# A change to a kernel

A Trainium2 kernel in Tile for eight cores. Each change is traced through the code before it is run; then its result is given, and at the end why.

## The inputs

From the reference program:

~~~python
kernel_name = 'mk_conv_preact_d1_conv_nchw384_f7a290'
_drawn_inputs = setup_float32
def setup_float32(seed: int = 0):
    np.random.seed(seed)
    _w = jnp.asarray
    def _rec_inputs():
        import jax
        import jax.numpy as jnp
        _gk = jax.random.key(0)
        x = 7.572e-06 + 1 * jax.random.normal(jax.random.fold_in(_gk, 1), (32, 384, 28, 28), jnp.float32)
        return x
    x = _rec_inputs()
    def _L0_conv_setup():
        import jax, jax.numpy as jnp
        import numpy as np
        B, C, H, W = (32, 384, 28, 28)
        E, HID, K = (4, 384, 2)
        key = jax.random.key(0)
        ks = jax.random.split(key, 5)
        x = jax.random.normal(ks[0], (B, C, H, W), jnp.float32)
        gate_w = jax.random.normal(ks[1], (C, E), jnp.float32) * 0.02
        gate_b = jnp.zeros((E,), jnp.float32)
        w1 = jax.random.normal(ks[2], (E, HID, C), jnp.float32) * 0.02
        b1 = jnp.zeros((E, HID), jnp.float32)
        w2 = jax.random.normal(ks[3], (E, C, HID), jnp.float32) * 0.02
        b2 = jnp.zeros((E, C), jnp.float32)
        return {'x': x, 'gate_w': gate_w, 'gate_b': gate_b, 'w1': w1, 'b1': b1, 'w2': w2, 'b2': b2}
    _L0_conv_all = _L0_conv_setup()
    _L0_conv_in = {k: v for k, v in _L0_conv_all.items() if k in ('gate_w', 'gate_b', 'w1', 'b1', 'w2', 'b2', )}
    del _L0_conv_all
    return {
        "x": x,
        "L0_conv_gate_w": _L0_conv_in["gate_w"],
        "L0_conv_gate_b": _L0_conv_in["gate_b"],
        "L0_conv_w1": _L0_conv_in["w1"],
        "L0_conv_b1": _L0_conv_in["b1"],
        "L0_conv_w2": _L0_conv_in["w2"],
        "L0_conv_b2": _L0_conv_in["b2"],
    }
def setup_float32(seed=0):
    import zlib
    import numpy as np
    out = dict(_drawn_inputs(seed))
    spreads = {'L0_conv_gate_b': (0.0, 0.1), 'L0_conv_b1': (0.0, 0.1), 'L0_conv_b2': (0.0, 0.1)}
    factors = {}
    for name, (base, spread) in spreads.items():
        noise = np.random.default_rng([zlib.crc32(name.encode()), seed]).standard_normal(out[name].shape)
        drawn = base * np.exp(spread * noise) if base else spread * noise
        out[name] = jnp.asarray(drawn.astype(out[name].dtype))
    for name, factor in factors.items():
        out[name] = (out[name] * factor).astype(out[name].dtype)
    return out
def setup_inputs():
    return {k: jnp.asarray(v).astype(jnp.bfloat16) for k, v in setup_float32(0).items()}
~~~

## The kernel

This version passes the check below.

~~~python
from contextlib import ExitStack
from concourse import mybir
from concourse.libnrt import (
    PhysicalAddress,
    get_dma_mask_from_physical,
    logical_to_physical_core_id,
)
FP32 = mybir.dt.float32
BF16 = mybir.dt.bfloat16
ALU = mybir.AluOpType
ACTF = mybir.ActivationFunctionType
AX = mybir.AxisListType
ENG = mybir.EngineType
R = 8
BL = 4
C = 384
HW = 784
E = 4
KC = 3
NT = 8
N = 392
T = BL * HW
GT = 25
GROUP = 12
HO = C // 2
LAG = 4
SBT = 4
def input_shard_spec():
    return {
        "x": (("core_a", "core_b", "hbm"), None, None, None),
        "L0_conv_w2": (("core_a", "core_b"), "hbm", None),
    }
def kernel(tc, ins, outs):
    nc = tc.nc
    x = ins["x"]
    gw, gb = ins["L0_conv_gate_w"], ins["L0_conv_gate_b"]
    w1, b1 = ins["L0_conv_w1"], ins["L0_conv_b1"]
    w2, b2 = ins["L0_conv_w2"], ins["L0_conv_b2"]
    out = outs[0]
    groups = [list(range(R))]
    ND = NT - SBT
    recv = nc.dram_tensor("recv_buf", (ND, R - 1, 128, KC * N), BF16)
    wrow = nc.dram_tensor("wrow_buf", (GT, 128), BF16)
    with ExitStack() as st:
        cpool = st.enter_context(tc.sbuf_pool(name="const", bufs=1))
        wk = st.enter_context(tc.sbuf_pool(name="work", bufs=2))
        ps1 = st.enter_context(tc.psum_pool(name="ps1", bufs=3))
        ps2 = st.enter_context(tc.psum_pool(name="ps2", bufs=2))
        pst = st.enter_context(tc.psum_pool(name="pst", bufs=2))
        pss = st.enter_context(tc.psum_pool(name="pss", bufs=1))
        WP = KC * HO
        w2p = cpool.tile([128, WP], BF16, name="w2p")
        w2m = cpool.tile([128, E, KC, 128], BF16, name="w2m")
        w2T = cpool.tile([128, R * WP], BF16, name="w2T")
        every = cpool.tile([16, R, 8], FP32, name="every")
        mine = cpool.tile([16, 8], FP32, name="mine")
        land = cpool.tile([128, SBT * (R - 1) * KC * N], BF16, name="land")
        recvs = land[:].rearrange("p (s r f) -> p s r f", s=SBT, r=R - 1)
        ms = st.enter_context(tc.manual_schedule(engines={ENG.PE, ENG.Pool, ENG.DVE, ENG.Activation}))
        ident = cpool.tile([128, 128], BF16, name="ident")
        mt = cpool.tile([32, C], BF16, name="mt")
        nc.gpsimd.memset(mt[:], 1.0)
        nc.gpsimd.affine_select(out=mt[:], in_=mt[:], compare_op=ALU.is_ge, fill=0.0,
                                base=0, pattern=[[1, C]], channel_multiplier=-GROUP)
        nc.gpsimd.affine_select(out=mt[:], in_=mt[:], compare_op=ALU.is_ge, fill=0.0,
                                base=GROUP - 1, pattern=[[-1, C]], channel_multiplier=GROUP)
        nc.gpsimd.memset(ident[:], 0.0)
        nc.gpsimd.affine_select(out=ident[:], in_=ident[:], compare_op=ALU.not_equal, fill=1.0,
                                base=0, pattern=[[-1, 128]], channel_multiplier=1)
        xs = cpool.tile([128, NT, KC, N], BF16, name="xs")
        w1n = cpool.tile([128, E, KC, C], BF16, name="w1n")
        w2n = cpool.tile([128, 2, C], BF16, name="w2n")
        gwt = cpool.tile([128, KC, E], BF16, name="gwt")
        b1t = cpool.tile([128, E, KC], BF16, name="b1t")
        gbt = cpool.tile([128, E], BF16, name="gbt")
        b2t = cpool.tile([128, KC, E], BF16, name="b2t")
        xv = x[:, :, :, :].rearrange("b (k p) h w -> b p k (h w)", p=128)
        w1v = w1[:, :, :].rearrange("e (k p) c -> p e k c", p=128)
        def load_x(eng, b, k):
            eng.dma_start(out=xs[:, 2 * b:2 * b + 2, k, :], in_=xv[b, :, k].rearrange("p (t n) -> p t n", t=2))
        def load_w(eng, wn, wv, e):
            eng.dma_start(out=wn[:, e], in_=wv[:, e])
        for h in range(2):
            nc.sync.dma_start(out=xs[:, h, 0, :], in_=xv[0, :, 0, h * N:(h + 1) * N])
        load_x(nc.sync, 0, 1)
        load_x(nc.sync, 0, 2)
        load_w(nc.sync, w1n, w1v, 0)
        load_x(nc.sync, 1, 0)
        load_w(nc.sync, w1n, w1v, 1)
        nc.sync.dma_start(out=w2n[:, 0], in_=w2[0, :128])
        nc.sync.dma_start(out=w2n[:HO - 128, 1], in_=w2[0, 128:])
        load_x(nc.sync, 1, 1)
        load_w(nc.sync, w1n, w1v, 2)
        load_w(nc.sync, w1n, w1v, 3)
        nc.sync.dma_start(out=b1t[:], in_=b1[:, :].rearrange("e (k p) -> p e k", p=128))
        load_x(nc.sync, 1, 2)
        for k in range(KC):
            load_x(nc.sync, 2, k)
        for k in range(KC):
            load_x(nc.sync, 3, k)
        nc.sync.dma_start(out=gwt[:], in_=gw[:, :].rearrange("(k p) e -> p k e", p=128))
        nc.sync.dma_start(out=gbt[:], in_=gb[:].partition_broadcast(128))
        for k in range(KC):
            nc.sync.dma_start(out=b2t[:, k], in_=b2[:, k * 128:(k + 1) * 128].rearrange("e p -> p e"))
        xh = cpool.tile([128, KC, GT * 128], BF16, name="xh")
        rk = cpool.tile([128, GT, E], FP32, name="rk")
        for e in range(E):
            nc.gpsimd.memset(rk[:, :, e], float(E - 1 - e))
        nc.gpsimd.memset(rk[64:, GT - 1], 64.0)
        nc.gpsimd.memset(xh[:, :, T:], 0.0)
        ones = cpool.tile([128, 16], BF16, name="ones")
        ones32 = cpool.tile([1, 128], FP32, name="ones32")
        same = cpool.tile([128, KC, C], BF16, name="same")
        w1T = cpool.tile([128, E, KC, C], BF16, name="w1T")
        b1f = cpool.tile([128, E, KC], FP32, name="b1f")
        wbc = cpool.tile([128, T], BF16, name="wbc")
        H = N // 2
        rounds = [(i, 0, KC, 0, N) for i in range(LAG)] + [(i, k, k + 1, 0, N) for i in range(LAG, NT) for k in range(KC)]
        rounds[-1:] = [(NT - 1, KC - 1, KC, 0, H), (NT - 1, KC - 1, KC, H, N)]
        NS = len(rounds)
        cc = st.enter_context(tc.collective(replica_groups=groups, shared_outs=[every[:], recv[:, :, :, :], land[:], w2T[:]], sems=NS + 2))
        nhalf = cpool.tile([128, 2, KC], FP32, name="nhalf")
        nc.vector.memset(nhalf[:], -0.5)
        warm = cpool.tile([128, 512], BF16, name="warm")
        nc.vector.memset(warm[:], 0.0)
        nc.vector.memset(ones[:], 1.0)
        nc.vector.memset(ones32[:], 1.0)
        def keep_warm(n, cols=512):
            pz = ps2.tile([128, 512], FP32, name="p2")
            for _ in range(n):
                nc.tensor.matmul(pz[:, :cols], warm[:, :128], warm[:, :cols], start=True, stop=True)
        def make_same(k):
            pa = pst.tile([128, C], FP32, name="pt")
            nc.tensor.matmul(pa[:], mt[:, k * 128:(k + 1) * 128], mt[:], start=True, stop=True)
            nc.scalar.copy(out=same[:, k], in_=pa[:])
        st6 = cpool.tile([128, BL, KC, 2, 6], FP32, name="st6")
        mv = cpool.tile([128, BL, KC, 2], FP32, name="mv")
        msq = cpool.tile([128, BL, KC], FP32, name="msq")
        hl = cpool.tile([128, BL, KC, 2, 2], BF16, name="hl")
        gs = cpool.tile([128, BL, KC, 2], FP32, name="gs")
        mean = cpool.tile([128, BL, KC], FP32, name="mean")
        ex2 = cpool.tile([128, BL, KC], FP32, name="ex2")
        var = cpool.tile([128, BL, KC], FP32, name="var")
        rstd = cpool.tile([128, BL, KC], FP32, name="rstd")
        def bn(b, lo=0, hi=6):
            for j in range(lo, hi):
                k, h = divmod(j, 2)
                nc.vector.bn_stats(out=st6[:, b, k, h], in_=xs[:, 2 * b + h, k, :])
        def stat_pre(b0, b1_):
            for b in range(b0, b1_):
                for k in range(KC):
                    nc.vector.bn_aggr(out=mv[:, b, k], in_=st6[:, b, k])
            s = slice(b0, b1_)
            nc.vector.tensor_tensor(out=msq[:, s], in0=mv[:, s, :, 0], in1=mv[:, s, :, 0], op=ALU.mult)
            nc.vector.tensor_tensor(out=mv[:, s, :, 1], in0=mv[:, s, :, 1], in1=msq[:, s], op=ALU.add)
            nc.vector.tensor_copy(out=hl[:, s, :, 0], in_=mv[:, s])
            nc.vector.tensor_tensor(out=hl[:, s, :, 1], in0=mv[:, s], in1=hl[:, s, :, 0], op=ALU.subtract)
        def stat_mm(b0, b1_):
            n = b1_ - b0
            pg = pss.tile([128, KC, n, 2, 2], FP32, name="small")
            for j in range(KC):
                ks = [k for k in range(KC) if abs(k - j) <= 1]
                for k in ks:
                    nc.tensor.matmul(pg[:, j], same[:, k, j * 128:(j + 1) * 128], hl[:, b0:b1_, k],
                                     start=(k == ks[0]), stop=(k == ks[-1]))
            return pg
        def stat_post(b0, b1_, pg):
            s = slice(b0, b1_)
            gv = gs[:, s].rearrange("p b k f -> p k b f")
            with nc.allow_low_precision("sum of two terms"):
                nc.vector.tensor_reduce(out=gv, in_=pg[:].rearrange("p k b t f -> p k b f t"), axis=AX.X, op=ALU.add)
            nc.vector.scalar_tensor_tensor(out=msq[:, s], in0=gs[:, s, :, 0], scalar=1.0 / (GROUP * GROUP), in1=gs[:, s, :, 0],
                                           op0=ALU.mult, op1=ALU.mult)
            nc.vector.tensor_scalar(out=ex2[:, s], in0=gs[:, s, :, 1], scalar1=1.0 / GROUP, scalar2=1e-5,
                                    op0=ALU.mult, op1=ALU.add)
            nc.vector.tensor_tensor(out=var[:, s], in0=ex2[:, s], in1=msq[:, s], op=ALU.subtract)
            nc.gpsimd.tensor_tensor(out=rstd[:, s], in0=var[:, s], in1=nhalf[:, 0:b1_ - b0], op=ALU.pow)
            nc.vector.tensor_scalar(out=mean[:, s], in0=gs[:, s, :, 0], scalar1=1.0 / GROUP, scalar2=None, op0=ALU.mult)
        def norm(i):
            b = i // 2
            for k in range(KC):
                nc.vector.tensor_scalar(out=xh[:, k, i * N:(i + 1) * N], in0=xs[:, i, k, :],
                                        scalar1=mean[:, b, k:k + 1], scalar2=rstd[:, b, k:k + 1],
                                        op0=ALU.subtract, op1=ALU.mult)
        def norm2(b):
            for k in range(KC):
                nc.vector.tensor_scalar(out=xh[:, k, b * HW:(b + 1) * HW].rearrange("p (t n) -> p t n", t=2),
                                        in0=xs[:, 2 * b:2 * b + 2, k, :],
                                        scalar1=mean[:, b, k:k + 1], scalar2=rstd[:, b, k:k + 1],
                                        op0=ALU.subtract, op1=ALU.mult)
        def transposes(wn, wT, e, js=(0, 1, 2)):
            for j in js:
                pt = pst.tile([128, C], BF16, name="pt")
                for i in range(KC):
                    nc.tensor.transpose(pt[:, i * 128:(i + 1) * 128], wn[:, e, i, j * 128:(j + 1) * 128], ident[:])
                nc.scalar.copy(out=wT[:, e, j], in_=pt[:])
        def share_w2():
            pt = pst.tile([128, KC, HO], BF16, name="pt")
            for k in range(KC):
                for h, n in ((0, 128), (1, HO - 128)):
                    nc.tensor.transpose(pt[:, k, h * 128:h * 128 + n], w2n[:n, h, k * 128:(k + 1) * 128], ident[:n, :n])
            nc.scalar.copy(out=w2p[:], in_=pt[:].rearrange("p k o -> p (k o)"))
            inc = cc.remote_dma_broadcast_einops(w2T[:].rearrange("p (r f) -> p r f", r=R), w2p[:],
                                                 remote_sem=cc.sems[NS + 1], repeat="R p f -> S p R f")
            cc.wait_inc(cc.sems[NS + 1], inc, acquire=[w2T[:]])
        def join_w2(e):
            for a in range(2):
                nc.scalar.copy(out=w2m[:, e, :, a * 64:(a + 1) * 64],
                               in_=w2T[:, (2 * e + a) * WP:(2 * e + a + 1) * WP].rearrange("p (k o) -> p k o", k=KC)[:, :, 128 - 128 * a:192 - 128 * a])
        def w2_block(e, k, m):
            if m == 1:
                return w2m[:, e, k]
            at = 2 * e * WP + k * HO + m // 2 * (WP + 64)
            return w2T[:, at:at + 128]
        hd = {}
        def mm1(i, e, between=()):
            between = list(between)
            per = -(-len(between) // KC)
            if e == 0:
                hd[i] = wk.tile([128, E, KC, N], BF16, name="hdn", bufs=LAG)
            for m in range(KC):
                p = ps1.tile([128, N], FP32, name="p1")
                for k in range(KC):
                    nc.tensor.matmul(p[:], w1T[:, e, k, m * 128:(m + 1) * 128], xh[:, k, i * N:(i + 1) * N],
                                     start=(k == 0), stop=(k == KC - 1))
                nc.scalar.activation(out=hd[i][:, e, m], in_=p[:], func=ACTF.Relu, bias=b1f[:, e, m:m + 1], scale=1.0)
                for _ in range(min(per, len(between))):
                    transposes(*between.pop(0))
        gate_ps = []
        def gate_mm(t0, t1):
            if not gate_ps:
                gate_ps.append(pss.tile([128, GT, E], FP32, name="small"))
            for t in range(t0, t1):
                for k in range(KC):
                    nc.tensor.matmul(gate_ps[0][:, t], xh[:, k, t * 128:(t + 1) * 128], gwt[:, k], start=(k == 0), stop=(k == KC - 1))
        keep_warm(4)
        make_same(0)
        make_same(1)
        keep_warm(4)
        make_same(2)
        bn(0)
        stat_pre(0, 1)
        transposes(w1n, w1T, 0)
        keep_warm(2)
        pg = stat_mm(0, 1)
        bn(1, 0, 2)
        stat_post(0, 1, pg)
        bn(1, 2, 4)
        transposes(w1n, w1T, 1)
        keep_warm(1)
        share_w2()
        norm(0)
        nc.vector.tensor_copy(out=b1f[:], in_=b1t[:])
        norm(1)
        mm1(0, 0, [(w1n, w1T, 2, (j,)) for j in range(KC)])
        bn(1, 4, 6)
        stat_pre(1, 2)
        bn(2, 0, 2)
        mm1(0, 1, [(w1n, w1T, 3, (j,)) for j in range(KC)])
        pg = stat_mm(1, 2)
        stat_post(1, 2, pg)
        bn(2, 2, 4)
        norm2(1)
        mm1(0, 2)
        mm1(0, 3)
        bn(2, 4, 6)
        bn(3)
        stat_pre(2, 4)
        for i, e in [(i, e) for i in (1, 2) for e in range(E)][:-1]:
            mm1(i, e)
            if i == 2:
                join_w2(e)
            if (i, e) == (1, 2):
                pg = stat_mm(2, 4)
                stat_post(2, 4, pg)
                norm2(2)
                norm2(3)
            if (i, e) == (2, 0):
                gate_mm(0, GT)
        L = cpool.tile([128, GT, E], FP32, name="L")
        nc.vector.tensor_tensor(out=L[:], in0=gate_ps[0][:], in1=gbt[:].unsqueeze(1).to_broadcast([128, GT, E]), op=ALU.add)
        for d in range(1, E):
            g = cpool.tile([128, GT, E - d], FP32, name=f"g{d}")
            nc.vector.tensor_tensor(out=g[:], in0=L[:, :, :E - d], in1=L[:, :, d:], op=ALU.is_ge)
            nc.vector.tensor_tensor(out=rk[:, :, d:], in0=rk[:, :, d:], in1=g[:], op=ALU.add)
            nc.vector.tensor_tensor(out=rk[:, :, :E - d], in0=rk[:, :, :E - d], in1=g[:], op=ALU.subtract)
        oh = cpool.tile([128, 2, GT, E], FP32, name="oh")
        nc.vector.tensor_scalar(out=oh[:, 0], in0=rk[:], scalar1=0.0, scalar2=None, op0=ALU.is_equal)
        nc.vector.tensor_scalar(out=oh[:, 1], in0=rk[:], scalar1=1.0, scalar2=None, op0=ALU.is_equal)
        pres = cpool.tile([128, 2, E], BF16, name="pres")
        nc.vector.tensor_reduce(out=pres[:], in_=oh[:].rearrange("p k t e -> p k e t"), axis=AX.X, op=ALU.max)
        pcnt = pst.tile([128, 8], FP32, name="pt")
        nc.tensor.matmul(pcnt[:16], ones[:], pres[:].rearrange("p k e -> p (k e)"), start=True, stop=True)
        nc.vector.tensor_copy(out=mine[:], in_=pcnt[:16])
        mx = cpool.tile([128, GT], FP32, name="mx")
        nc.vector.tensor_reduce(out=mx[:], in_=L[:], axis=AX.X, op=ALU.max)
        nc.vector.tensor_tensor(out=L[:], in0=L[:], in1=mx[:].unsqueeze(2).to_broadcast([128, GT, E]), op=ALU.subtract)
        S = cpool.tile([128, GT, E], FP32, name="S")
        nc.scalar.activation(out=S[:], in_=L[:], func=ACTF.Exp)
        rs = cpool.tile([128, GT], FP32, name="rs")
        nc.vector.tensor_reduce(out=rs[:], in_=S[:], axis=AX.X, op=ALU.add)
        ohS = cpool.tile([128, GT, E], FP32, name="ohS")
        nc.vector.tensor_tensor(out=ohS[:], in0=oh[:, 1], in1=S[:], op=ALU.mult)
        nc.vector.reciprocal(out=rs[:], in_=rs[:])
        tv = cpool.tile([128, GT], FP32, name="tv")
        nc.vector.tensor_reduce(out=tv[:], in_=ohS[:], axis=AX.X, op=ALU.add)
        w0 = cpool.tile([128, GT], FP32, name="w0")
        nc.vector.scalar_tensor_tensor(out=w0[:], in0=tv[:], scalar=-1.0, in1=rs[:], op0=ALU.add, op1=ALU.mult)
        mm1(2, 3)
        join_w2(3)
        nc.scalar.activation(out=w0[:], in_=w0[:], func=ACTF.Exp)
        nc.vector.tensor_scalar(out=w0[:], in0=w0[:], scalar1=1.0, scalar2=None, op0=ALU.add)
        w0b = cpool.tile([128, GT], BF16, name="w0b")
        with nc.allow_low_precision("routing weight in bf16"):
            nc.vector.reciprocal(out=w0b[:], in_=w0[:])
        inc = cc.remote_dma_broadcast_einops(every[:], mine[:], remote_sem=cc.sems[NS], repeat="R p f -> S p R f")
        cc.wait_inc(cc.sems[NS], inc, acquire=[every[:]])
        for e in range(E):
            mm1(3, e)
            if e == 0:
                pw = pst.tile([GT, 128], BF16, name="pt")
                nc.tensor.transpose(pw[:], w0b[:], ident[:])
                w0T = cpool.tile([GT, 128], BF16, name="w0T")
                nc.vector.tensor_copy(out=w0T[:], in_=pw[:])
                nc.sync.dma_start(out=wrow[:, :], in_=w0T[:])
                wflat = wrow[:, :].flatten()
                nc.sync.dma_start(out=wbc[:, N:], in_=wflat[N:T].partition_broadcast(128))
                pb = pst.tile([128, 4, 128], FP32, name="pt")
                for t in range(4):
                    nc.tensor.matmul(pb[:, t], w0b[:, t:t + 1].to_broadcast([128, 128]), ident[:], start=True, stop=True)
                nc.vector.tensor_copy(out=wbc[:, :N], in_=pb[:].rearrange("p t n -> p (t n)")[:, :N])
            if e == 1:
                pp = pss.tile([128, R * 8], FP32, name="small")
                nc.tensor.matmul(pp[:], ones32[:], every[0:1].rearrange("p r f -> p (r f)"), start=True, stop=True)
        P = cpool.tile([128, 2, E], FP32, name="P")
        nc.vector.tensor_reduce(out=P[:], in_=pp[:].rearrange("p (r k e) -> p k e r", r=R, k=2), axis=AX.X, op=ALU.add)
        nc.vector.tensor_scalar(out=P[:], in0=P[:], scalar1=0.5, scalar2=None, op0=ALU.is_ge)
        dP = cpool.tile([128, E], FP32, name="dP")
        nc.vector.tensor_tensor(out=dP[:], in0=P[:, 0], in1=P[:, 1], op=ALU.subtract)
        B1 = cpool.tile([128, KC], FP32, name="B1")
        dB = cpool.tile([128, KC], FP32, name="dB")
        tmpb = cpool.tile([128, KC, E], FP32, name="tmpb")
        tmpc = cpool.tile([128, KC, E], FP32, name="tmpc")
        def bias_terms():
            nc.vector.tensor_tensor(out=tmpb[:], in0=b2t[:], in1=P[:, 1].unsqueeze(1).to_broadcast([128, KC, E]), op=ALU.mult)
            nc.vector.tensor_tensor(out=tmpc[:], in0=b2t[:], in1=dP[:].unsqueeze(1).to_broadcast([128, KC, E]), op=ALU.mult)
            nc.vector.tensor_reduce(out=B1[:], in_=tmpb[:], axis=AX.X, op=ALU.add)
            nc.vector.tensor_reduce(out=dB[:], in_=tmpc[:], axis=AX.X, op=ALU.add)
        ces = {}
        def coef(i, e):
            ces[i, e] = wk.tile([128, N], BF16, name="ce", bufs=3)
            nc.vector.tensor_scalar(out=ces[i, e][:], in0=wbc[:, i * N:(i + 1) * N], scalar1=dP[:, e:e + 1],
                                    scalar2=P[:, 1, e:e + 1], op0=ALU.mult, op1=ALU.add)
        def scale_h(i, e):
            if (i, e) not in ces:
                coef(i, e)
            if e + 1 < E:
                coef(i, e + 1)
            nc.vector.tensor_tensor(out=hd[i][:, e], in0=hd[i][:, e],
                                    in1=ces.pop((i, e))[:].unsqueeze(1).to_broadcast([128, KC, N]), op=ALU.mult)
        def resid(i):
            sl = slice(i * N, (i + 1) * N)
            xr = wk.tile([128, KC, N], FP32, name="xr")
            for m in range(KC):
                nc.vector.scalar_tensor_tensor(out=xr[:, m], in0=wbc[:, sl], scalar=dB[:, m:m + 1], in1=xs[:, i, m],
                                               op0=ALU.mult, op1=ALU.add)
            return xr
        todo = []
        def ahead(n):
            for _ in range(min(n, len(todo))):
                scale_h(*todo.pop(0))
        def mm2(i, xr):
            for m in range(KC):
                for lo, hi in [(lo, hi) for ti, a, _, lo, hi in rounds if ti == i and (a == m or ti < LAG)]:
                    p = ps2.tile([128, 512], FP32, name="p2")
                    for e in range(E):
                        for k in range(KC):
                            nc.tensor.matmul(p[:, lo:hi], w2_block(e, k, m), hd[i][:, e, k, lo:hi],
                                             start=(e == 0 and k == 0), stop=(e == E - 1 and k == KC - 1))
                    if m > 0:
                        ahead(2)
                    nc.vector.scalar_tensor_tensor(out=xs[:, i, m, lo:hi], in0=p[:, lo:hi], scalar=B1[:, m:m + 1],
                                                   in1=xr[:, m, lo:hi], op0=ALU.add, op1=ALU.add)
        for e in range(E):
            scale_h(0, e)
        bias_terms()
        xr = resid(0)
        todo += [(i, e) for i in range(1, LAG) for e in range(E)]
        for i in range(NT):
            while todo and todo[0][0] == i:
                ahead(1)
            mm2(i, xr)
            if i + 1 < NT:
                xr = resid(i + 1)
            if i + LAG < NT:
                for e in range(E):
                    mm1(i + LAG, e)
                ahead(4)
                todo += [(i + LAG, e) for e in range(E)]
        ov = out[:, :, :, :].rearrange("(r b) (k p) h w -> b p r k (h w)", r=R, p=128)
        def landing(i, a, b, lo, hi):
            slot = recv[i].rearrange("r p f -> p r f") if i < ND else recvs[:, i - ND]
            return slot.rearrange("p r (k n) -> p r k n", n=N)[:, :, a:b, lo:hi]
        def route(arm, r):
            first = arm.logical - arm.logical % R
            phys = [PhysicalAddress.from_phys(logical_to_physical_core_id(first + q, arm.node_id_4, trn_type="TRN2")) for q in (0, r)]
            return phys[0], get_dma_mask_from_physical(phys[1].phys, phys[0].phys)
        for arm in tc.SwitchCoreId([ENG.Pool, ENG.SP]):
            rank = arm.logical % R
            if rank == 0:
                total = sum(bin(route(arm, r)[1]).count("1") for r in range(1, R))
                for s, (i, a, b, lo, hi) in enumerate(rounds):
                    src = landing(i, a, b, lo, hi)
                    bb, h = divmod(i, 2)
                    dst = ov[bb, :, :, a:b, h * N:(h + 1) * N]
                    if lo == 0 and hi < N:
                        cc.wait_inc(cc.sems[s], total, acquire=[src])
                        continue
                    nc.sync.dma_start(out=dst[:, 0], in_=xs[:, i, a:b])
                    cc.wait_inc(cc.sems[s], total, acquire=[src])
                    for k in range(b - a):
                        nc.sync.dma_start(out=dst[:, 1:, k], in_=landing(i, a, b, 0, N)[:, :, k])
                continue
            to, mask = route(arm, rank)
            for s, (i, a, b, lo, hi) in enumerate(rounds):
                cc.remote_dma(landing(i, a, b, lo, hi)[:, rank - 1], xs[:, i, a:b, lo:hi], remote_sem=cc.sems[s],
                              pid=to.pnc, routing_id=to.rid, dma_engine_mask=mask)
~~~

## The check

Each version is built for the chip and then run in the instruction-level simulator with its race detector on. The run must end, and the outputs must be finite and agree with the reference within bounds. A version can fail by a data race, a semaphore race, a deadlock, NaN or inf, wrong values, a read of memory that it has not written, or a refusal by the build. The simulator fills memory that was never written with NaN and refuses most reads of bytes that still belong to an earlier tile. Tile gives a tile its slot at its first write; tiles of one tag take their slots in the order in which the code first writes them, while other ready work may be reordered; a deadlock over slots is found when the kernel is built.

## Change 1, to the kernel above

~~~diff
--- before.py
+++ after.py
@@ -18,7 +18,8 @@
 E = 4
 KC = 3
 NT = 8
-N = 392
+N = 480
+TILES = [(b, h * 392, 392) for b in range(3) for h in range(2)] + [(3, 0, 480), (3, 480, 304)]
 T = BL * HW
 GT = 25
 GROUP = 12
@@ -39,7 +40,9 @@
     out = outs[0]
     groups = [list(range(R))]
     ND = NT - SBT
-    recv = nc.dram_tensor("recv_buf", (ND, R - 1, 128, KC * N), BF16)
+    NMAX_D = max(n for _, _, n in TILES[:ND])
+    recv = nc.dram_tensor("recv_buf", (ND, R - 1, 128, KC * NMAX_D), BF16)
+    first = [b * HW + lo for b, lo, _ in TILES]
     wrow = nc.dram_tensor("wrow_buf", (GT, 128), BF16)
     with ExitStack() as st:
         cpool = st.enter_context(tc.sbuf_pool(name="const", bufs=1))
@@ -54,8 +57,8 @@
         w2T = cpool.tile([128, R * WP], BF16, name="w2T")
         every = cpool.tile([16, R, 8], FP32, name="every")
         mine = cpool.tile([16, 8], FP32, name="mine")
-        land = cpool.tile([128, SBT * (R - 1) * KC * N], BF16, name="land")
-        recvs = land[:].rearrange("p (s r f) -> p s r f", s=SBT, r=R - 1)
+        slot = [(R - 1) * KC * sum(n for _, _, n in TILES[ND:i]) for i in range(NT + 1)]
+        land = cpool.tile([128, slot[NT]], BF16, name="land")
         ms = st.enter_context(tc.manual_schedule(engines={ENG.PE, ENG.Pool, ENG.DVE, ENG.Activation}))
         ident = cpool.tile([128, 128], BF16, name="ident")
         mt = cpool.tile([32, C], BF16, name="mt")
@@ -67,7 +70,7 @@
         nc.gpsimd.memset(ident[:], 0.0)
         nc.gpsimd.affine_select(out=ident[:], in_=ident[:], compare_op=ALU.not_equal, fill=1.0,
                                 base=0, pattern=[[-1, 128]], channel_multiplier=1)
-        xs = cpool.tile([128, NT, KC, N], BF16, name="xs")
+        xs = cpool.tile([128, BL, KC, HW], BF16, name="xs")
         w1n = cpool.tile([128, E, KC, C], BF16, name="w1n")
         w2n = cpool.tile([128, 2, C], BF16, name="w2n")
         gwt = cpool.tile([128, KC, E], BF16, name="gwt")
@@ -77,11 +80,11 @@
         xv = x[:, :, :, :].rearrange("b (k p) h w -> b p k (h w)", p=128)
         w1v = w1[:, :, :].rearrange("e (k p) c -> p e k c", p=128)
         def load_x(eng, b, k):
-            eng.dma_start(out=xs[:, 2 * b:2 * b + 2, k, :], in_=xv[b, :, k].rearrange("p (t n) -> p t n", t=2))
+            eng.dma_start(out=xs[:, b, k], in_=xv[b, :, k])
         def load_w(eng, wn, wv, e):
             eng.dma_start(out=wn[:, e], in_=wv[:, e])
         for h in range(2):
-            nc.sync.dma_start(out=xs[:, h, 0, :], in_=xv[0, :, 0, h * N:(h + 1) * N])
+            nc.sync.dma_start(out=xs[:, 0, 0, h * 392:(h + 1) * 392], in_=xv[0, :, 0, h * 392:(h + 1) * 392])
         load_x(nc.sync, 0, 1)
         load_x(nc.sync, 0, 2)
         load_w(nc.sync, w1n, w1v, 0)
@@ -114,9 +117,10 @@
         w1T = cpool.tile([128, E, KC, C], BF16, name="w1T")
         b1f = cpool.tile([128, E, KC], FP32, name="b1f")
         wbc = cpool.tile([128, T], BF16, name="wbc")
-        H = N // 2
-        rounds = [(i, 0, KC, 0, N) for i in range(LAG)] + [(i, k, k + 1, 0, N) for i in range(LAG, NT) for k in range(KC)]
-        rounds[-1:] = [(NT - 1, KC - 1, KC, 0, H), (NT - 1, KC - 1, KC, H, N)]
+        size = [n for _, _, n in TILES]
+        H = size[-1] // 2
+        rounds = [(i, 0, KC, 0, size[i]) for i in range(LAG)] + [(i, k, k + 1, 0, size[i]) for i in range(LAG, NT) for k in range(KC)]
+        rounds[-1:] = [(NT - 1, KC - 1, KC, 0, H), (NT - 1, KC - 1, KC, H, size[-1])]
         NS = len(rounds)
         cc = st.enter_context(tc.collective(replica_groups=groups, shared_outs=[every[:], recv[:, :, :, :], land[:], w2T[:]], sems=NS + 2))
         nhalf = cpool.tile([128, 2, KC], FP32, name="nhalf")
@@ -145,7 +149,7 @@
         def bn(b, lo=0, hi=6):
             for j in range(lo, hi):
                 k, h = divmod(j, 2)
-                nc.vector.bn_stats(out=st6[:, b, k, h], in_=xs[:, 2 * b + h, k, :])
+                nc.vector.bn_stats(out=st6[:, b, k, h], in_=xs[:, b, k, h * 392:(h + 1) * 392])
         def stat_pre(b0, b1_):
             for b in range(b0, b1_):
                 for k in range(KC):
@@ -176,16 +180,12 @@
             nc.vector.tensor_tensor(out=var[:, s], in0=ex2[:, s], in1=msq[:, s], op=ALU.subtract)
             nc.gpsimd.tensor_tensor(out=rstd[:, s], in0=var[:, s], in1=nhalf[:, 0:b1_ - b0], op=ALU.pow)
             nc.vector.tensor_scalar(out=mean[:, s], in0=gs[:, s, :, 0], scalar1=1.0 / GROUP, scalar2=None, op0=ALU.mult)
-        def norm(i):
-            b = i // 2
+        def tile_of(t, i, k, lo=0, hi=None):
+            b, at, n = TILES[i]
+            return t[:, b, k, at + lo:at + (n if hi is None else hi)]
+        def norm(b, lo=0, hi=HW):
             for k in range(KC):
-                nc.vector.tensor_scalar(out=xh[:, k, i * N:(i + 1) * N], in0=xs[:, i, k, :],
-                                        scalar1=mean[:, b, k:k + 1], scalar2=rstd[:, b, k:k + 1],
-                                        op0=ALU.subtract, op1=ALU.mult)
-        def norm2(b):
-            for k in range(KC):
-                nc.vector.tensor_scalar(out=xh[:, k, b * HW:(b + 1) * HW].rearrange("p (t n) -> p t n", t=2),
-                                        in0=xs[:, 2 * b:2 * b + 2, k, :],
+                nc.vector.tensor_scalar(out=xh[:, k, b * HW + lo:b * HW + hi], in0=xs[:, b, k, lo:hi],
                                         scalar1=mean[:, b, k:k + 1], scalar2=rstd[:, b, k:k + 1],
                                         op0=ALU.subtract, op1=ALU.mult)
         def transposes(wn, wT, e, js=(0, 1, 2)):
@@ -216,14 +216,20 @@
         def mm1(i, e, between=()):
             between = list(between)
             per = -(-len(between) // KC)
+            n = TILES[i][2]
             if e == 0:
                 hd[i] = wk.tile([128, E, KC, N], BF16, name="hdn", bufs=LAG)
+            outer = (i, e) == (0, 0)
+            ps = [ps1.tile([128, N], FP32, name="p1") for _ in range(KC)] if outer else None
+            for k, m in [(k, m) for k in range(KC) for m in range(KC)] if outer else []:
+                nc.tensor.matmul(ps[m][:, :n], w1T[:, e, k, m * 128:(m + 1) * 128], xh[:, k, first[i]:first[i] + n],
+                                 start=(k == 0), stop=(k == KC - 1))
             for m in range(KC):
-                p = ps1.tile([128, N], FP32, name="p1")
-                for k in range(KC):
-                    nc.tensor.matmul(p[:], w1T[:, e, k, m * 128:(m + 1) * 128], xh[:, k, i * N:(i + 1) * N],
+                p = ps[m] if outer else ps1.tile([128, N], FP32, name="p1")
+                for k in range(0 if outer else KC):
+                    nc.tensor.matmul(p[:, :n], w1T[:, e, k, m * 128:(m + 1) * 128], xh[:, k, first[i]:first[i] + n],
                                      start=(k == 0), stop=(k == KC - 1))
-                nc.scalar.activation(out=hd[i][:, e, m], in_=p[:], func=ACTF.Relu, bias=b1f[:, e, m:m + 1], scale=1.0)
+                nc.scalar.activation(out=hd[i][:, e, m, :n], in_=p[:, :n], func=ACTF.Relu, bias=b1f[:, e, m:m + 1], scale=1.0)
                 for _ in range(min(per, len(between))):
                     transposes(*between.pop(0))
         gate_ps = []
@@ -249,9 +255,9 @@
         transposes(w1n, w1T, 1)
         keep_warm(1)
         share_w2()
-        norm(0)
+        norm(0, 0, 392)
         nc.vector.tensor_copy(out=b1f[:], in_=b1t[:])
-        norm(1)
+        norm(0, 392)
         mm1(0, 0, [(w1n, w1T, 2, (j,)) for j in range(KC)])
         bn(1, 4, 6)
         stat_pre(1, 2)
@@ -260,7 +266,7 @@
         pg = stat_mm(1, 2)
         stat_post(1, 2, pg)
         bn(2, 2, 4)
-        norm2(1)
+        norm(1)
         mm1(0, 2)
         mm1(0, 3)
         bn(2, 4, 6)
@@ -273,8 +279,8 @@
             if (i, e) == (1, 2):
                 pg = stat_mm(2, 4)
                 stat_post(2, 4, pg)
-                norm2(2)
-                norm2(3)
+                norm(2)
+                norm(3)
             if (i, e) == (2, 0):
                 gate_mm(0, GT)
         L = cpool.tile([128, GT, E], FP32, name="L")
@@ -317,18 +323,19 @@
         cc.wait_inc(cc.sems[NS], inc, acquire=[every[:]])
         for e in range(E):
             mm1(3, e)
-            if e == 0:
+            if e == 1:
                 pw = pst.tile([GT, 128], BF16, name="pt")
                 nc.tensor.transpose(pw[:], w0b[:], ident[:])
                 w0T = cpool.tile([GT, 128], BF16, name="w0T")
                 nc.vector.tensor_copy(out=w0T[:], in_=pw[:])
                 nc.sync.dma_start(out=wrow[:, :], in_=w0T[:])
+                N0 = TILES[0][2]
                 wflat = wrow[:, :].flatten()
-                nc.sync.dma_start(out=wbc[:, N:], in_=wflat[N:T].partition_broadcast(128))
+                nc.sync.dma_start(out=wbc[:, N0:], in_=wflat[N0:T].partition_broadcast(128))
                 pb = pst.tile([128, 4, 128], FP32, name="pt")
                 for t in range(4):
                     nc.tensor.matmul(pb[:, t], w0b[:, t:t + 1].to_broadcast([128, 128]), ident[:], start=True, stop=True)
-                nc.vector.tensor_copy(out=wbc[:, :N], in_=pb[:].rearrange("p t n -> p (t n)")[:, :N])
+                nc.vector.tensor_copy(out=wbc[:, :N0], in_=pb[:].rearrange("p t n -> p (t n)")[:, :N0])
             if e == 1:
                 pp = pss.tile([128, R * 8], FP32, name="small")
                 nc.tensor.matmul(pp[:], ones32[:], every[0:1].rearrange("p r f -> p (r f)"), start=True, stop=True)
@@ -348,22 +355,24 @@
             nc.vector.tensor_reduce(out=dB[:], in_=tmpc[:], axis=AX.X, op=ALU.add)
         ces = {}
         def coef(i, e):
+            n = TILES[i][2]
             ces[i, e] = wk.tile([128, N], BF16, name="ce", bufs=3)
-            nc.vector.tensor_scalar(out=ces[i, e][:], in0=wbc[:, i * N:(i + 1) * N], scalar1=dP[:, e:e + 1],
+            nc.vector.tensor_scalar(out=ces[i, e][:, :n], in0=wbc[:, first[i]:first[i] + n], scalar1=dP[:, e:e + 1],
                                     scalar2=P[:, 1, e:e + 1], op0=ALU.mult, op1=ALU.add)
         def scale_h(i, e):
+            n = TILES[i][2]
             if (i, e) not in ces:
                 coef(i, e)
             if e + 1 < E:
                 coef(i, e + 1)
-            nc.vector.tensor_tensor(out=hd[i][:, e], in0=hd[i][:, e],
-                                    in1=ces.pop((i, e))[:].unsqueeze(1).to_broadcast([128, KC, N]), op=ALU.mult)
+            nc.vector.tensor_tensor(out=hd[i][:, e, :, :n], in0=hd[i][:, e, :, :n],
+                                    in1=ces.pop((i, e))[:, :n].unsqueeze(1).to_broadcast([128, KC, n]), op=ALU.mult)
         def resid(i):
-            sl = slice(i * N, (i + 1) * N)
-            xr = wk.tile([128, KC, N], FP32, name="xr")
+            n = TILES[i][2]
+            xr = wk.tile([128, KC, N], FP32, name="xr", bufs=1)
             for m in range(KC):
-                nc.vector.scalar_tensor_tensor(out=xr[:, m], in0=wbc[:, sl], scalar=dB[:, m:m + 1], in1=xs[:, i, m],
-                                               op0=ALU.mult, op1=ALU.add)
+                nc.vector.scalar_tensor_tensor(out=xr[:, m, :n], in0=wbc[:, first[i]:first[i] + n], scalar=dB[:, m:m + 1],
+                                               in1=tile_of(xs, i, m), op0=ALU.mult, op1=ALU.add)
             return xr
         todo = []
         def ahead(n):
@@ -379,7 +388,7 @@
                                              start=(e == 0 and k == 0), stop=(e == E - 1 and k == KC - 1))
                     if m > 0:
                         ahead(2)
-                    nc.vector.scalar_tensor_tensor(out=xs[:, i, m, lo:hi], in0=p[:, lo:hi], scalar=B1[:, m:m + 1],
+                    nc.vector.scalar_tensor_tensor(out=tile_of(xs, i, m, lo, hi), in0=p[:, lo:hi], scalar=B1[:, m:m + 1],
                                                    in1=xr[:, m, lo:hi], op0=ALU.add, op1=ALU.add)
         for e in range(E):
             scale_h(0, e)
@@ -399,8 +408,11 @@
                 todo += [(i + LAG, e) for e in range(E)]
         ov = out[:, :, :, :].rearrange("(r b) (k p) h w -> b p r k (h w)", r=R, p=128)
         def landing(i, a, b, lo, hi):
-            slot = recv[i].rearrange("r p f -> p r f") if i < ND else recvs[:, i - ND]
-            return slot.rearrange("p r (k n) -> p r k n", n=N)[:, :, a:b, lo:hi]
+            if i < ND:
+                at = recv[i].rearrange("r p f -> p r f")
+            else:
+                at = land[:, slot[i]:slot[i + 1]].rearrange("p (r f) -> p r f", r=R - 1)
+            return at.rearrange("p r (k n) -> p r k n", k=KC)[:, :, a:b, lo:hi]
         def route(arm, r):
             first = arm.logical - arm.logical % R
             phys = [PhysicalAddress.from_phys(logical_to_physical_core_id(first + q, arm.node_id_4, trn_type="TRN2")) for q in (0, r)]
@@ -411,17 +423,17 @@
                 total = sum(bin(route(arm, r)[1]).count("1") for r in range(1, R))
                 for s, (i, a, b, lo, hi) in enumerate(rounds):
                     src = landing(i, a, b, lo, hi)
-                    bb, h = divmod(i, 2)
-                    dst = ov[bb, :, :, a:b, h * N:(h + 1) * N]
-                    if lo == 0 and hi < N:
+                    bb, at, n = TILES[i]
+                    dst = ov[bb, :, :, a:b, at:at + n]
+                    if lo == 0 and hi < n:
                         cc.wait_inc(cc.sems[s], total, acquire=[src])
                         continue
-                    nc.sync.dma_start(out=dst[:, 0], in_=xs[:, i, a:b])
+                    nc.sync.dma_start(out=dst[:, 0], in_=tile_of(xs, i, slice(a, b)))
                     cc.wait_inc(cc.sems[s], total, acquire=[src])
                     for k in range(b - a):
-                        nc.sync.dma_start(out=dst[:, 1:, k], in_=landing(i, a, b, 0, N)[:, :, k])
+                        nc.sync.dma_start(out=dst[:, 1:, k], in_=landing(i, a, b, 0, n)[:, :, k])
                 continue
             to, mask = route(arm, rank)
             for s, (i, a, b, lo, hi) in enumerate(rounds):
-                cc.remote_dma(landing(i, a, b, lo, hi)[:, rank - 1], xs[:, i, a:b, lo:hi], remote_sem=cc.sems[s],
+                cc.remote_dma(landing(i, a, b, lo, hi)[:, rank - 1], tile_of(xs, i, slice(a, b), lo, hi), remote_sem=cc.sems[s],
                               pid=to.pnc, routing_id=to.rid, dma_engine_mask=mask)
~~~

### Trace

1. The hunks, in order.
- Constants: `N = 480` becomes a maximum width. `TILES` gives six tiles of 392 for images 0–2, then 480 and 304 for image 3.
- `recv` is sized by `NMAX_D`, and `first` lists start columns.
- `land` is now sliced with offsets in `slot`.
- `xs` goes from `[128, NT, KC, N]` to `[128, BL, KC, HW]`; its loads and `bn` are re-indexed.
- `rounds` uses `size[i]`; `H` becomes 304 // 2 = 152.
- `norm` and `norm2` merge; `tile_of` is added.
- `mm1`: hidden tile `hdn` and PSUM tag `p1` are 480 wide. The first call runs k outermost over three `p1` tiles.
- The routing-weight block moves from `e == 0` to `e == 1`.
- `ce` and `xr` are 480 wide; `xr` gets `bufs=1`.
- `mm2` output, `landing`, stores and `remote_dma` use `tile_of` and the new offsets.

2. Tile geometry. `first = [b * HW + lo ...]` gives 0, 392, 784, 1176, 1568, 1960, 2352, 2832. The last ends at 2832 + 304 = 3136 = T. Every column of `wbc`, and of `xh` up to T, is covered once, with no overlap.

3. Landing buffers. `NMAX_D` is the maximum over tiles 0–3, which is 392, so `recv` has its old size and `k=KC` splits f into 3 × 392. `slot[i]` is 0 for i ≤ 4, then 21·392 = 8232, 16464, 16464 + 10080 = 26544, and 26544 + 6384 = 32928 at i = 8. For i = 6 the slice holds 10080 = 7·3·480; for i = 7, 6384 = 7·3·304. Each rearrange divides exactly, and the slots are disjoint.

4. Could a new name shadow something? `route` assigns its own local `first`. `bb, at, n = TILES[i]` binds kernel-level `at` and `n`, but `mm1`, `coef`, `scale_h`, `resid`, `tile_of`, `w2_block` and `share_w2` all bind theirs locally. The old local `slot` of `landing` is gone, so it sees the outer list. `N` is never assigned inside `kernel`. All names resolve.

5. Loads and statistics. `xs[:, b, k]` takes 784 columns from `xv[b, :, k]`. The two first loads fill `xs[:, 0, 0]` at 0:392 and 392:784. `bn` reads halves 0 and 1 at 392 each, the same values as before. All 4 × 3 rows of `xs` are loaded before the norms and statistics that depend on them.

6. Norms. `norm(0, 0, 392)` and `norm(0, 392)` fill `xh` columns 0–783; `norm(1)`, `norm(2)` and `norm(3)` fill the rest. `mm1(0, 0)` reads 0:392, after the first norm. Tile 6 reads 2352:2832, all of it image 3, so one mean per image is still right. `gate_mm` reads to 3200, where the padding is memset.

7. First `mm1`. Does k-outer break accumulation? The three `p1` tiles are three banks: 480·4 = 1920 bytes fits one 2 KiB bank, and bufs=3. The Trainium skill's PSUM page says a start flag clears bits over its own 2 KiB bank only, so groups open at once in different banks do not disturb each other. For each m the order is k = 0 with start, 1, then 2 with stop. PSUM totals 3 + 2 + 2 + 1 = 8 banks.

8. Can slots deadlock there? All three `p1` tiles are first written at k = 0, with no earlier `p1` user. PE then runs three blocks of `transposes`; the third needs a `pt` slot freed by ACT's copy of the first, which follows only the activation of m = 0, whose matmuls are already done. `mm1(0, 1)` needs `p1` slot 0, freed by that same activation. No cycle.

9. Partially written tiles. For n = 392 or 304, `hdn` is written `[:, e, m, :n]`, scaled `[:, e, :, :n]` and read in `mm2` at `lo:hi`, where hi ≤ size[i]. `ce` and `xr` are also used only to n or hi. `p1` is read `[:, :n]`. The never-written tails stay unread.

10. `xr` with one buffer. `resid(i + 1)` is called after `mm2(i, xr)`. Both the writer and the only readers, `scalar_tensor_tensor` in `mm2`, are VectorE instructions held in code order by `manual_schedule`. The last read of tile i precedes the first write of tile i + 1, so the slot's release waits on nothing later. The reuse costs nothing but overlap.

11. Moved routing block. `w0b` exists before the loop. `wbc` is first read in `coef(0, 0)`, after the loop; the DMA writes `wbc[:, 392:]` from `wflat[392:3136]` and VectorE writes `:392`. `pw`, `pb` and `pp` keep their order, and `small` still follows `gate_ps`, long since read.

12. SBUF sum, bytes per partition, rounded up to 32 per tile. Up to `land`: 1152 + 3072 + 9216 + 256 + 32 + 65856 = 79584. `ident`, `mt`, `xs`, `w1n`, `w2n` and four small tiles bring 110304. `xh`, `rk`, `ones`, `ones32`, `same`, `w1T`, `b1f` and `wbc` bring 148320. `nhalf`, `warm` and the statistics tiles bring 150560. Routing and bias tiles bring 154400. Work: `hdn` 4·11520 = 46080, `ce` 3·960 = 2880, `xr` 5760, together 54720. Total 209120, against about 208 KiB, which leaves about 3,700. A second `xr` buffer would have exceeded it. Whether the collective context takes SBUF is not printed.

13. `mm2` and rounds. Tile 0: `(0, 0, 3, 0, 392)`, each m over 0:392. Tile 6: three rounds of 480, inside `p2`'s 512. Tile 7: k = 0 and 1 at 304, then (0, 152) and (152, 304). There are 4 + 12 + 1 = 17 rounds, as before, with `sems=NS + 2`. Output goes to `tile_of(xs, i, m, lo, hi)`, columns at+lo to at+hi: for the last, 632:784.

14. Sends and stores. Is another tile's write mixed into a read? Tile 0's send reads `xs[:, 0, 0:3, 0:392]`; tile 1's VectorE writes land at 392:784, disjoint bytes. A send depends on `mm2`'s writes of its own range. A coarser overlap test would only add waits on VectorE, which never waits on these sends, since they come last in the code. The source is now three 784-byte runs per partition, with dim 0 still the partition. `total` still counts mask bits, and each semaphore serves one round.

15. Rank 0. `hi < n` skips only the round (0, 152). The closing round, lo = 152, stores `xs` and `landing(..., 0, 304)` after waits on both halves' semaphores. For i = 6, hi = n = 480, so it stores normally.

16. Weighing. No fault was found. The tightest place is SBUF, with about 3,700 bytes spare by the count of step 12. The riskiest new access is the reuse of the single `xr`, closed by `xr = resid(i + 1)` standing after `mm2(i, xr)` on one engine. The forecast is that the run should end with the same values as before.

Verdict before the run: it passes the check (chance of passing: 87 in 100).

### Result

The version was refused by the build.

~~~text
AssertionError: expected contiguous dims after the partition dim: ap=[[9408, 128], [784, 3], [1, 392]]
~~~

## Trying a fix

The message's dims are one row of `xs`, 4·3·784 = 9408 elements, over 128 partitions, then 3 channel blocks 784 apart and 392 unit-step columns. That is `tile_of(xs, i, slice(a, b), lo, hi)` for a round with a = 0, b = 3, the source of `cc.remote_dma`. The new `xs` layout `[128, BL, KC, HW]` set it off: before, blocks lay 392 apart and the three formed one run of 1176. Step 14 noted the three runs without objecting. The four rounds with i < LAG share the slip; later rounds take one block. Each send has to name one run per partition, so it is cut by block, keeping `xs`. Rank 0 must then expect `b - a` times `total`. Changing `xs` back would break image-wide accesses. Ordinary stores already have strided sources, so they stay.

~~~diff
--- before.py
+++ after.py
@@ -430,5 +430,5 @@
                         continue
                     nc.sync.dma_start(out=dst[:, 0], in_=tile_of(xs, i, slice(a, b)))
-                    cc.wait_inc(cc.sems[s], total, acquire=[src])
+                    cc.wait_inc(cc.sems[s], total * (b - a), acquire=[src])
                     for k in range(b - a):
                         nc.sync.dma_start(out=dst[:, 1:, k], in_=landing(i, a, b, 0, n)[:, :, k])
@@ -436,4 +436,5 @@
             to, mask = route(arm, rank)
             for s, (i, a, b, lo, hi) in enumerate(rounds):
-                cc.remote_dma(landing(i, a, b, lo, hi)[:, rank - 1], tile_of(xs, i, slice(a, b), lo, hi), remote_sem=cc.sems[s],
-                              pid=to.pnc, routing_id=to.rid, dma_engine_mask=mask)
+                for k in range(a, b):
+                    cc.remote_dma(landing(i, k, k + 1, lo, hi)[:, rank - 1], tile_of(xs, i, slice(k, k + 1), lo, hi),
+                                  remote_sem=cc.sems[s], pid=to.pnc, routing_id=to.rid, dma_engine_mask=mask)
~~~

Every send now has one block, so its source is one run of at most 480 elements per partition, and its destination is one run too. Rank 0 waits for three times `total` in the four wide rounds and for `total` in the other thirteen, so every increment is counted. Sends per core rise from 17 to 25, with no more memory or semaphores. The risks are a stride rule on the `recv` destination, whose rows stay 1176 apart, and the tight SBUF total. A pass is likely. Chance of passing: 77 in 100.

The patched version passed the check.

The run bears out that the refused operand belonged to `cc.remote_dma`, since the strided store of `xs` stayed and builds; on a chip the patched version was not run. The patch cures the fault for the check. It gives up one send per wide round and keeps the rest of the change. The other wait, under `if lo == 0 and hi < n`, keeps plain `total`, right only while such a round has one block.

## Why change 1 failed

The rule is that an SBUF source of `cc.remote_dma` must be one contiguous run after the partition dim. It comes from the message, and the passing run ties it to the send. In the passing kernel `xs[:, i, a:b, lo:hi]` kept it: a wide round took whole neighbouring blocks, which fold into one run, and a round over part of a tile took one block.

On a chip. The build refuses this version, so no program exists and nothing reaches a chip.

The trace in hindsight. Step 14 failed. Of the source's new access pattern it tested only the partition dimension, and it took it for granted that `cc.remote_dma` accepts a strided free pattern. Step 5 had likewise checked the re-indexed `xs` only for coverage.

Writing out the access pattern before and after would have exposed the change: `[392, 3], [1, 392]` folds into one run, `[784, 3], [1, 392]` does not. The printed rounds add a hint, since every send of less than a whole tile takes a single channel block, so the passing kernel never sent a broken run. The refusal itself is stated only by the message; the printed lines show the lost contiguity.

Step 15 is wrong about one store: the closing round's store of `xs` stands before that round's `cc.wait_inc` and touches none of the `acquire=` buffers, whose later accesses such a wait holds, so only the `landing` stores wait for both halves. That slip did not decide the result. Step 16's "No fault was found" falls with step 14. The SBUF total in step 12 and the 17 rounds in step 13 hold on recount.

To carry over. When a change re-lays out a tile that `cc.remote_dma` sends, write out each source's steps and counts after the partition dim and check that they still fold into one run. If the send is split per channel block, multiply the announced count by the number of sends.
